# Residual plus a per-sample 64×64 matrix gathered by condition index

A Trainium2 kernel in raw Bass, and a series of changes to it. Each change is traced through the code, then its result is given.

Samples are laid out two per pair over 128 partitions; VectorE forms table row numbers from `condition`, a one-column matmul spreads them over the partitions, and a GpSimd gather fetches the weight rows. VectorE adds 1 on the diagonal of `gathered`, which supplies the residual, and transposes 32×32 blocks into `w_all`. TensorE then runs eight turns of four pairs: turns 0–3 use 64-row matmuls on `w_all`, turns 4–7 use 128-row block-diagonal weights in `w_diag`. Two sets of `product` alternate between turns and fill all eight PSUM banks; ScalarE and VectorE copy them to `y_sb`, and the sync queue stores from there. Semaphores order every step between engines, among them `x_loaded`, `w_gathered`, `w_ready`, `multiplied`, the two `moved_by_` counters and `stored`.

## The reference

~~~python
import numpy as np
import jax
import jax.numpy as jnp
def _softmax(x, axis=-1):
    return jax.nn.softmax(x, axis=axis)
def _gelu(x):
    return jax.nn.gelu(x, approximate=True)
def _silu(x):
    return jax.nn.silu(x)
def _sigmoid(x):
    return jax.nn.sigmoid(x)
def _layernorm(x, axis=-1, eps=1e-05):
    m = jnp.mean(x, axis=axis, keepdims=True)
    v = jnp.var(x, axis=axis, keepdims=True)
    return (x - m) / jnp.sqrt(v + eps)
def _scatter_add(tgt, idx, src, axis=0):
    return tgt.at[idx].add(src)
def _segment_sum(src, seg, n):
    return jax.ops.segment_sum(src, seg, n)
kernel_name = 'mk_cond_resid_d1_seqx_r4_102d6b'
def setup_inputs(seed: int=0):
    np.random.seed(seed)
    _w = jnp.asarray
    def _rec_inputs():
        import jax
        import jax.numpy as jnp
        _rk = jax.random.key(seed)
        x = -7.109e-05 + 0.9999 * jax.random.normal(jax.random.fold_in(_rk, 1), (64, 64, 512), jnp.float32)
        _lenS = 64 - jax.random.randint(jax.random.fold_in(_rk, 7), (64,), 0, max(1, 64 // 4) + 1, jnp.int32)
        _lenS2 = 64 - jax.random.randint(jax.random.fold_in(_rk, 8), (64,), 0, max(1, 64 // 4) + 1, jnp.int32)
        itok_B_1_198 = jax.random.randint(jax.random.fold_in(_rk, 11), (64,), 1, 199, jnp.int32)
        return (x, itok_B_1_198)
    x, itok_B_1_198 = _rec_inputs()
    def _L0_cond_setup():
        import jax, jax.numpy as jnp
        import numpy as np
        B, C, T = (128, 64, 512)
        S, D = (200, 64)
        key = jax.random.key(seed)
        k1, k2, k3 = jax.random.split(key, 3)
        x = jax.random.normal(k1, (B, C, T), dtype=jnp.float32)
        conditions = jax.random.randint(k2, (B,), 0, S, dtype=jnp.int64)
        weights = jax.random.normal(k3, (S, C, D), dtype=jnp.float32) / jnp.sqrt(jnp.float32(C))
        return {'x': x, 'conditions': conditions, 'weights': weights}
    _L0_cond_all = _L0_cond_setup()
    _L0_cond_in = {k: v for k, v in _L0_cond_all.items() if k in ('weights',)}
    del _L0_cond_all
    return {'x': x, 'itok_B_1_198': itok_B_1_198, 'L0_cond_weights': _L0_cond_in['weights']}
def reference(x, itok_B_1_198, L0_cond_weights):
    import jax
    import jax.numpy as jnp
    def _L0_cond_ref(x, conditions, weights):
        import jax, jax.numpy as jnp
        import numpy as np
        B, C, T = (128, 64, 512)
        S, D = (200, 64)
        w = weights[conditions]
        return jnp.einsum('bct,bcd->bdt', x, w)
    x = x + _L0_cond_ref(x, itok_B_1_198, L0_cond_weights)
    return x
_drawn_inputs = setup_inputs
def setup_inputs(seed=0):
    import zlib
    import numpy as np
    out = dict(_drawn_inputs(seed))
    spreads = {}
    factors = {}
    for name, (base, spread) in spreads.items():
        noise = np.random.default_rng([zlib.crc32(name.encode()), seed]).standard_normal(out[name].shape)
        drawn = base * np.exp(spread * noise) if base else spread * noise
        out[name] = jnp.asarray(drawn.astype(out[name].dtype))
    for name, factor in factors.items():
        out[name] = (out[name] * factor).astype(out[name].dtype)
    return out
~~~

## The kernel

This version passes the check below.

~~~python
import concourse.bass as bass
from concourse import mybir
from contextlib import ExitStack
PAIR = 2
def conditioned_residual_kernel(nc: bass.Bass, x: bass.AP, conditions: bass.AP, table: bass.AP, out: bass.AP):
    fp32 = mybir.dt.float32
    i32 = mybir.dt.int32
    ALU = mybir.AluOpType
    P, PAIRS, T = x.shape
    C = D = P // PAIR
    Q = 32
    K = C // Q
    TURNS = PAIRS // 4
    SETS = 2
    LAST = TURNS - 1
    TILED = TURNS // 2
    ctx = ExitStack()
    with ctx:
        def sbuf(name, shape, dtype):
            return ctx.enter_context(nc.sbuf_tensor(name, shape, dtype))
        def semaphore(name):
            return ctx.enter_context(nc.semaphore(name))
        x_sb = sbuf("x_sb", [P, PAIRS, T], fp32)
        y_sb = sbuf("y_sb", [P, PAIRS, T], fp32)
        condition = sbuf("condition", [1, PAIR, Q], i32)
        row_along = sbuf("row_along", [1, PAIR, K, Q], fp32)
        one = sbuf("one", [1, 1], fp32)
        zero = sbuf("zero", [P, 1], fp32)
        piece = sbuf("piece", [P, K], fp32)
        table_row = sbuf("table_row", [P, 1], i32)
        gathered = sbuf("gathered", [P, D * Q], fp32)
        w_all = sbuf("w_all", [P, D, PAIRS], fp32)
        w_diag = sbuf("w_diag", [P, PAIRS - 4 * TILED, PAIR * D], fp32)
        product = [[ctx.enter_context(nc.psum_tensor(f"product{s}_{h}", [P, 2, T], fp32)) for h in range(PAIR)]
                   for s in range(SETS)]
        x_loaded = [semaphore(f"x_loaded{turn}") for turn in range(TURNS)]
        condition_loaded = semaphore("condition_loaded")
        one_set = semaphore("one_set")
        zero_set = semaphore("zero_set")
        rows_along = semaphore("rows_along")
        rows_spread = semaphore("rows_spread")
        pieces_set = semaphore("pieces_set")
        rows_known = semaphore("rows_known")
        w_gathered = semaphore("w_gathered")
        identity_added = semaphore("identity_added")
        w_ready = semaphore("w_ready")
        w_zeroed = semaphore("w_zeroed")
        w_placed_by_act = semaphore("w_placed_by_act")
        w_placed_by_dve = semaphore("w_placed_by_dve")
        multiplied = semaphore("multiplied")
        moved_by_act = semaphore("moved_by_act")
        moved_by_dve = semaphore("moved_by_dve")
        stored = semaphore("stored")
        block = ctx.enter_context(nc.Block())
        def halves(h):
            return slice(h * C, (h + 1) * C)
        def pairs_of(turn):
            return slice(4 * turn, 4 * turn + 4)
        def round_of(turn, j):
            return slice(4 * turn + 2 * j, 4 * turn + 2 * j + 2)
        @block.sync
        def _(sp):
            for turn in range(TURNS):
                sp.dma_start(x_sb[:, pairs_of(turn), :], x[:, pairs_of(turn), :]).then_inc(x_loaded[turn], 16)
            for turn in range(LAST):
                sp.wait_ge(moved_by_act, turn + 1)
                sp.wait_ge(moved_by_dve, turn + 1)
                sp.dma_start(out[:, pairs_of(turn), :], y_sb[:, pairs_of(turn), :]).then_inc(stored, 16)
            for j in range(2):
                sp.wait_ge(moved_by_act, TURNS + j)
                sp.wait_ge(moved_by_dve, TURNS + j)
                sp.dma_start(out[:, round_of(LAST, j), :], y_sb[:, round_of(LAST, j), :]).then_inc(stored, 16)
            sp.wait_ge(stored, 16 * (TURNS + 1))
        @block.scalar
        def _(act):
            act.dma_start(condition[:, :, :], conditions).then_inc(condition_loaded, 16)
            act.wait_ge(zero_set, 1)
            for h in range(PAIR):
                nc.scalar.copy(w_diag[halves(h), :, (1 - h) * D:(2 - h) * D],
                               zero[halves(h), :].unsqueeze(2).to_broadcast([C, PAIRS - 4 * TILED, D])
                               ).then_inc(w_zeroed, 1)
            act.wait_ge(w_ready, 1)
            for turn in range(TURNS):
                if turn < TILED:
                    nc.scalar.copy(w_diag[halves(0), pairs_of(turn), 0:D],
                                   w_all[halves(0), :, pairs_of(TILED + turn)].rearrange("p d n -> p n d")
                                   ).then_inc(w_placed_by_act, 1)
                if turn < LAST:
                    act.wait_ge(multiplied, turn + 1)
                    nc.scalar.copy(y_sb[:, 4 * turn:4 * turn + 2, :], product[turn % SETS][0][:, :, :]
                                   ).then_inc(moved_by_act, 1)
            for j in range(2):
                act.wait_ge(multiplied, TURNS + j)
                nc.scalar.copy(y_sb[:, 4 * LAST + 2 * j, :], product[LAST % SETS][j][:, 0, :]).then_inc(moved_by_act, 1)
        @block.gpsimd
        def _(pool):
            for q in range(P // Q):
                nc.gpsimd.memset(piece[q * Q:(q + 1) * Q, 0:1], float(1 - q % K)).then_inc(pieces_set, 1)
            pool.wait_ge(rows_known, 1)
            nc.gpsimd.indirect_dma_start(gathered[:, :], None, table,
                                         bass.IndirectOffsetOnAxis(ap=table_row[:, 0:1], axis=0)
                                         ).then_inc(w_gathered, 16)
        @block.tensor
        def _(pe):
            pe.wait_ge(one_set, 1)
            pe.wait_ge(rows_along, K)
            nc.tensor.matmul(product[0][0][:, 0, 0:1], row_along[:, :, :, :].rearrange("one h k n -> one (h k n)"),
                             one[:, :], start=True, stop=True).then_inc(rows_spread, 1)
            pe.wait_ge(w_ready, 1)
            for turn in range(TURNS):
                pe.wait_ge(x_loaded[turn], 16)
                if turn >= SETS:
                    pe.wait_ge(moved_by_act, turn - SETS + 1)
                    pe.wait_ge(moved_by_dve, turn - SETS + 1)
                if turn == TILED:
                    pe.wait_ge(w_zeroed, 2)
                if turn >= TILED:
                    pe.wait_ge(w_placed_by_act, turn - TILED + 1)
                    pe.wait_ge(w_placed_by_dve, turn - TILED + 1)
                for j in range(2):
                    for g in range(2):
                        n = 4 * turn + 2 * j + g
                        if turn >= TILED:
                            product_of = nc.tensor.matmul(product[turn % SETS][j][:, g, :], w_diag[:, n - 4 * TILED, :],
                                                          x_sb[:, n, :], start=True, stop=True)
                            continue
                        for h in range(PAIR):
                            product_of = nc.tensor.matmul(product[turn % SETS][h][halves(g), j, :],
                                                          w_all[halves(h), :, n], x_sb[halves(h), n, :],
                                                          start=True, stop=True)
                    if turn == LAST or j == 1:
                        product_of.then_inc(multiplied, 1)
        @block.vector
        def _(dve):
            nc.vector.memset(zero[:, :], 0.0).then_inc(zero_set, 1)
            nc.vector.memset(one[:, :], 1.0).then_inc(one_set, 1)
            for q in range(P // Q):
                nc.vector.memset(piece[q * Q:(q + 1) * Q, 1:2], float(q % K)).then_inc(pieces_set, 1)
            dve.wait_ge(condition_loaded, 16)
            for k in range(K):
                nc.vector.tensor_scalar(row_along[:, :, k, :], condition[:, :, :], float(K), float(k), ALU.mult, ALU.add
                                        ).then_inc(rows_along, 1)
            dve.wait_ge(rows_spread, 1)
            nc.vector.tensor_copy(table_row[:, :], product[0][0][:, 0, 0:1]).then_inc(rows_known, 1)
            dve.wait_ge(pieces_set, 2 * (P // Q))
            dve.wait_ge(w_gathered, 16)
            diagonal = bass.AP(gathered, 0, [[D * Q, P], [Q + 1, Q], [Q * Q, K]])
            nc.vector.tensor_tensor(diagonal, diagonal, piece[:, :].unsqueeze(1).to_broadcast([P, Q, K]), ALU.add
                                    ).then_inc(identity_added, 1)
            dve.wait_ge(identity_added, 1)
            nc.vector.transpose(w_all[:, :, :], gathered[:, :].rearrange("p (d c) -> p d c", d=D)
                                ).then_inc(w_ready, 1)
            dve.wait_ge(w_ready, 1)
            for turn in range(LAST):
                if turn < TILED:
                    nc.vector.tensor_copy(w_diag[halves(1), pairs_of(turn), D:PAIR * D],
                                          w_all[halves(1), :, pairs_of(TILED + turn)].rearrange("p d n -> p n d")
                                          ).then_inc(w_placed_by_dve, 1)
                dve.wait_ge(multiplied, turn + 1)
                nc.vector.tensor_copy(y_sb[:, 4 * turn + 2:4 * turn + 4, :], product[turn % SETS][1][:, :, :]
                                      ).then_inc(moved_by_dve, 1)
            for j in range(2):
                dve.wait_ge(multiplied, TURNS + j)
                nc.vector.tensor_copy(y_sb[:, 4 * LAST + 2 * j + 1, :], product[LAST % SETS][j][:, 1, :]
                                      ).then_inc(moved_by_dve, 1)
def kernel(x, itok_B_1_198, L0_cond_weights):
    import numpy as np
    import concourse.bacc as bacc
    from concourse.bass_utils import run_bass_kernel_spmd
    nc = bacc.Bacc("TRN2", target_bir_lowering=False, num_devices=1)
    B, C, T = x.shape
    S, _, D = L0_cond_weights.shape
    Q = 32
    x_laid = np.asarray(x).reshape(B // PAIR, PAIR, C, T).transpose(1, 2, 0, 3).reshape(PAIR * C, B // PAIR, T)
    table = np.asarray(L0_cond_weights).reshape(S, C // Q, Q, D).transpose(0, 1, 3, 2).reshape(S * (C // Q), D * Q)
    arrays = {"x": np.ascontiguousarray(x_laid),
              "conditions": np.ascontiguousarray(np.asarray(itok_B_1_198).reshape(1, B // PAIR, PAIR).transpose(0, 2, 1)),
              "weights": np.ascontiguousarray(table)}
    args = [nc.dram_tensor(name, a.shape, mybir.dt.from_np(a.dtype), kind="ExternalInput").ap()
            for name, a in arrays.items()]
    out = nc.dram_tensor("out", x_laid.shape, mybir.dt.float32, kind="ExternalOutput").ap()
    conditioned_residual_kernel(nc, *args, out)
    result = run_bass_kernel_spmd(nc, [arrays], core_ids=[0])
    laid = np.asarray(result.results[0]["out"])
    tiled = laid[:, :B // 4].reshape(2, D, B // 16, PAIR, 2, T).transpose(2, 4, 0, 3, 1, 5).reshape(B // 2, D, T)
    whole = laid[:, B // 4:].reshape(PAIR, D, B // 4, T).transpose(2, 0, 1, 3).reshape(B // 2, D, T)
    return np.concatenate([tiled, whole])
~~~

## The check

Each version is built for the chip and then run in the instruction-level simulator with its race detector on. The run must end, and the outputs must be finite and agree with the reference within bounds. A version can fail by a data race (a PSUM bank conflict among them), a semaphore race, a deadlock, NaN or inf, wrong values, a read of memory that it has not written, or a refusal by the build. The simulator fills memory that was never written with NaN and refuses most reads of bytes that still belong to an earlier tile.

## Change 1, to the kernel above

~~~diff
--- before.py
+++ after.py
@@ -25,7 +25,6 @@
         condition = sbuf("condition", [1, PAIR, Q], i32)
         row_along = sbuf("row_along", [1, PAIR, K, Q], fp32)
         one = sbuf("one", [1, 1], fp32)
-        zero = sbuf("zero", [P, 1], fp32)
         piece = sbuf("piece", [P, K], fp32)
         table_row = sbuf("table_row", [P, 1], i32)
         gathered = sbuf("gathered", [P, D * Q], fp32)
@@ -36,7 +35,6 @@
         x_loaded = [semaphore(f"x_loaded{turn}") for turn in range(TURNS)]
         condition_loaded = semaphore("condition_loaded")
         one_set = semaphore("one_set")
-        zero_set = semaphore("zero_set")
         rows_along = semaphore("rows_along")
         rows_spread = semaphore("rows_spread")
         pieces_set = semaphore("pieces_set")
@@ -45,8 +43,7 @@
         identity_added = semaphore("identity_added")
         w_ready = semaphore("w_ready")
         w_zeroed = semaphore("w_zeroed")
-        w_placed_by_act = semaphore("w_placed_by_act")
-        w_placed_by_dve = semaphore("w_placed_by_dve")
+        w_placed = semaphore("w_placed")
         multiplied = semaphore("multiplied")
         moved_by_act = semaphore("moved_by_act")
         moved_by_dve = semaphore("moved_by_dve")
@@ -74,17 +71,14 @@
         @block.scalar
         def _(act):
             act.dma_start(condition[:, :, :], conditions).then_inc(condition_loaded, 16)
-            act.wait_ge(zero_set, 1)
-            for h in range(PAIR):
-                nc.scalar.copy(w_diag[halves(h), :, (1 - h) * D:(2 - h) * D],
-                               zero[halves(h), :].unsqueeze(2).to_broadcast([C, PAIRS - 4 * TILED, D])
-                               ).then_inc(w_zeroed, 1)
-            act.wait_ge(w_ready, 1)
             for turn in range(TURNS):
                 if turn < TILED:
-                    nc.scalar.copy(w_diag[halves(0), pairs_of(turn), 0:D],
-                                   w_all[halves(0), :, pairs_of(TILED + turn)].rearrange("p d n -> p n d")
-                                   ).then_inc(w_placed_by_act, 1)
+                    later = slice(4 * turn, 4 * turn + 4)
+                    act.wait_ge(w_ready, 1)
+                    for h in range(PAIR):
+                        nc.scalar.copy(w_diag[halves(h), later, h * D:(h + 1) * D],
+                                       w_all[halves(h), :, pairs_of(TILED + turn)].rearrange("p d n -> p n d")
+                                       ).then_inc(w_placed, 1)
                 if turn < LAST:
                     act.wait_ge(multiplied, turn + 1)
                     nc.scalar.copy(y_sb[:, 4 * turn:4 * turn + 2, :], product[turn % SETS][0][:, :, :]
@@ -96,6 +90,8 @@
         def _(pool):
             for q in range(P // Q):
                 nc.gpsimd.memset(piece[q * Q:(q + 1) * Q, 0:1], float(1 - q % K)).then_inc(pieces_set, 1)
+            pool.wait_ge(pieces_set, 2 * (P // Q))
+            nc.gpsimd.memset(w_diag[halves(1), :, 0:D], 0.0).then_inc(w_zeroed, 1)
             pool.wait_ge(rows_known, 1)
             nc.gpsimd.indirect_dma_start(gathered[:, :], None, table,
                                          bass.IndirectOffsetOnAxis(ap=table_row[:, 0:1], axis=0)
@@ -115,8 +111,7 @@
                 if turn == TILED:
                     pe.wait_ge(w_zeroed, 2)
                 if turn >= TILED:
-                    pe.wait_ge(w_placed_by_act, turn - TILED + 1)
-                    pe.wait_ge(w_placed_by_dve, turn - TILED + 1)
+                    pe.wait_ge(w_placed, PAIR * (turn - TILED + 1))
                 for j in range(2):
                     for g in range(2):
                         n = 4 * turn + 2 * j + g
@@ -132,7 +127,7 @@
                         product_of.then_inc(multiplied, 1)
         @block.vector
         def _(dve):
-            nc.vector.memset(zero[:, :], 0.0).then_inc(zero_set, 1)
+            nc.vector.memset(w_diag[halves(0), :, D:PAIR * D], 0.0).then_inc(w_zeroed, 1)
             nc.vector.memset(one[:, :], 1.0).then_inc(one_set, 1)
             for q in range(P // Q):
                 nc.vector.memset(piece[q * Q:(q + 1) * Q, 1:2], float(q % K)).then_inc(pieces_set, 1)
@@ -142,7 +137,6 @@
                                         ).then_inc(rows_along, 1)
             dve.wait_ge(rows_spread, 1)
             nc.vector.tensor_copy(table_row[:, :], product[0][0][:, 0, 0:1]).then_inc(rows_known, 1)
-            dve.wait_ge(pieces_set, 2 * (P // Q))
             dve.wait_ge(w_gathered, 16)
             diagonal = bass.AP(gathered, 0, [[D * Q, P], [Q + 1, Q], [Q * Q, K]])
             nc.vector.tensor_tensor(diagonal, diagonal, piece[:, :].unsqueeze(1).to_broadcast([P, Q, K]), ALU.add
@@ -150,12 +144,7 @@
             dve.wait_ge(identity_added, 1)
             nc.vector.transpose(w_all[:, :, :], gathered[:, :].rearrange("p (d c) -> p d c", d=D)
                                 ).then_inc(w_ready, 1)
-            dve.wait_ge(w_ready, 1)
             for turn in range(LAST):
-                if turn < TILED:
-                    nc.vector.tensor_copy(w_diag[halves(1), pairs_of(turn), D:PAIR * D],
-                                          w_all[halves(1), :, pairs_of(TILED + turn)].rearrange("p d n -> p n d")
-                                          ).then_inc(w_placed_by_dve, 1)
                 dve.wait_ge(multiplied, turn + 1)
                 nc.vector.tensor_copy(y_sb[:, 4 * turn + 2:4 * turn + 4, :], product[turn % SETS][1][:, :, :]
                                       ).then_inc(moved_by_dve, 1)
~~~

The change zeroes the unused quarters of `w_diag` with one GpSimd and one VectorE memset, gives ScalarE both placement copies under `w_placed`, and moves the `pieces_set` wait from VectorE to GpSimd. Two things are to be checked: whether every write of `piece` is ordered before the `tensor_tensor` that reads it, and whether `w_zeroed` and `w_placed` cover all of `w_diag` that each matmul reads.

`piece` gets eight memsets, four on GpSimd for column 0 and four on VectorE for column 1, each with `.then_inc(pieces_set, 1)`. `pool.wait_ge(pieces_set, 2 * (P // Q))` asks for 8, so it passes only when all eight have completed. GpSimd issues the gather behind that wait, the gather alone raises `w_gathered`, and VectorE waits for `w_gathered` at 16 before the `tensor_tensor`. Both columns are therefore written before the read.

Each pair of `w_diag` has four quarters. VectorE zeroes `halves(0)`, columns 64–127, and GpSimd zeroes `halves(1)`, columns 0–63; TensorE's `pe.wait_ge(w_zeroed, 2)` needs both. ScalarE writes the other two at `h * D:(h + 1) * D`, two increments of `w_placed` per four pairs. Turn 4 reads pairs 0–3 and waits for 2; turn 7 reads pairs 12–15 and waits for 8. ScalarE's queue is strict FIFO and its increments fire on completion, so each count covers the pairs its turn reads. All four quarters are in place at every matmul that reads `w_diag`.

Verdict: it passes the check.

Result: the version passed the check.

## Change 2, to the kernel above

~~~diff
--- before.py
+++ after.py
@@ -60,7 +60,9 @@
             return slice(4 * turn + 2 * j, 4 * turn + 2 * j + 2)
         @block.sync
         def _(sp):
-            for turn in range(TURNS):
+            for part in (slice(0, P // 8), slice(P // 8, P)):
+                sp.dma_start(x_sb[part, pairs_of(0), :], x[part, pairs_of(0), :]).then_inc(x_loaded[0], 16)
+            for turn in range(1, TURNS):
                 sp.dma_start(x_sb[:, pairs_of(turn), :], x[:, pairs_of(turn), :]).then_inc(x_loaded[turn], 16)
             for turn in range(LAST):
                 sp.wait_ge(moved_by_act, turn + 1)
@@ -108,7 +110,7 @@
                              one[:, :], start=True, stop=True).then_inc(rows_spread, 1)
             pe.wait_ge(w_ready, 1)
             for turn in range(TURNS):
-                pe.wait_ge(x_loaded[turn], 16)
+                pe.wait_ge(x_loaded[turn], 32 if turn == 0 else 16)
                 if turn >= SETS:
                     pe.wait_ge(moved_by_act, turn - SETS + 1)
                     pe.wait_ge(moved_by_dve, turn - SETS + 1)
~~~

The change splits the first turn's load of `x_sb` into two DMAs over partitions 0–15 and 16–127, both incrementing `x_loaded[0]`, and raises TensorE's wait for that turn to 32. Two things are to be checked: whether `x_loaded[0]` reaches 32 only after both DMAs have landed in full, and whether the two partition slices together cover all that turn 0's matmuls read.

The loop over `part` issues two DMAs, each with `.then_inc(x_loaded[0], 16)`, and the loop over later turns now starts at 1. So 32 is all that `x_loaded[0]` can ever receive. The Trainium skill, on its page "DMA: Bandwidth & Descriptors", says that only a DMA's full 16 means its data has landed, and that early increments of a second DMA can fill a lower count on a shared semaphore. TensorE's turn 0 waits for 32, the entire sum, so no share of either DMA can be missing, in whichever order they finish.

`P // 8` is 16, so the slices are partitions 0–15 and 16–127: 16 + 112 = 128 rows, with no gap and no overlap. Source and destination use the same `part` and the same pairs 0–3. Turn 0 reads `x_sb[halves(h), n, :]` for n from 0 to 3, which is partitions 0–63 and 64–127 of these pairs. All of it is loaded. Turns 1 to 7 keep one DMA and a wait of 16 each.

Verdict: it passes the check.

Result: the version passed the check.

## Change 3, on top of change 1

~~~diff
--- before.py
+++ after.py
@@ -13,6 +13,8 @@
     TURNS = PAIRS // 4
     SETS = 2
     LAST = TURNS - 1
+    LOADS = [(0, 0), (1, 1), (2, 2), (3, 3), (4, 5), (6, 7)]
+    STORES = [(0, 0), (1, 1), (2, 3), (4, 4), (5, 5), (6, 6)]
     TILED = TURNS // 2
     ctx = ExitStack()
     with ctx:
@@ -32,7 +34,7 @@
         w_diag = sbuf("w_diag", [P, PAIRS - 4 * TILED, PAIR * D], fp32)
         product = [[ctx.enter_context(nc.psum_tensor(f"product{s}_{h}", [P, 2, T], fp32)) for h in range(PAIR)]
                    for s in range(SETS)]
-        x_loaded = [semaphore(f"x_loaded{turn}") for turn in range(TURNS)]
+        x_loaded = {first: semaphore(f"x_loaded{first}") for first, _ in LOADS}
         condition_loaded = semaphore("condition_loaded")
         one_set = semaphore("one_set")
         rows_along = semaphore("rows_along")
@@ -51,23 +53,25 @@
         block = ctx.enter_context(nc.Block())
         def halves(h):
             return slice(h * C, (h + 1) * C)
-        def pairs_of(turn):
-            return slice(4 * turn, 4 * turn + 4)
+        def pairs_of(first, last):
+            return slice(4 * first, 4 * last + 4)
         def round_of(turn, j):
             return slice(4 * turn + 2 * j, 4 * turn + 2 * j + 2)
         @block.sync
         def _(sp):
-            for turn in range(TURNS):
-                sp.dma_start(x_sb[:, pairs_of(turn), :], x[:, pairs_of(turn), :]).then_inc(x_loaded[turn], 16)
-            for turn in range(LAST):
-                sp.wait_ge(moved_by_act, turn + 1)
-                sp.wait_ge(moved_by_dve, turn + 1)
-                sp.dma_start(out[:, pairs_of(turn), :], y_sb[:, pairs_of(turn), :]).then_inc(stored, 16)
+            for first, last in LOADS:
+                pairs = pairs_of(first, last)
+                sp.dma_start(x_sb[:, pairs, :], x[:, pairs, :]).then_inc(x_loaded[first], 16)
+            for first, last in STORES:
+                sp.wait_ge(moved_by_act, last + 1)
+                sp.wait_ge(moved_by_dve, last + 1)
+                pairs = pairs_of(first, last)
+                sp.dma_start(out[:, pairs, :], y_sb[:, pairs, :]).then_inc(stored, 16)
             for j in range(2):
                 sp.wait_ge(moved_by_act, TURNS + j)
                 sp.wait_ge(moved_by_dve, TURNS + j)
                 sp.dma_start(out[:, round_of(LAST, j), :], y_sb[:, round_of(LAST, j), :]).then_inc(stored, 16)
-            sp.wait_ge(stored, 16 * (TURNS + 1))
+            sp.wait_ge(stored, 16 * (len(STORES) + 2))
         @block.scalar
         def _(act):
             act.dma_start(condition[:, :, :], conditions).then_inc(condition_loaded, 16)
@@ -77,7 +81,7 @@
                     act.wait_ge(w_ready, 1)
                     for h in range(PAIR):
                         nc.scalar.copy(w_diag[halves(h), later, h * D:(h + 1) * D],
-                                       w_all[halves(h), :, pairs_of(TILED + turn)].rearrange("p d n -> p n d")
+                                       w_all[halves(h), :, pairs_of(TILED + turn, TILED + turn)].rearrange("p d n -> p n d")
                                        ).then_inc(w_placed, 1)
                 if turn < LAST:
                     act.wait_ge(multiplied, turn + 1)
@@ -104,7 +108,8 @@
                              one[:, :], start=True, stop=True).then_inc(rows_spread, 1)
             pe.wait_ge(w_ready, 1)
             for turn in range(TURNS):
-                pe.wait_ge(x_loaded[turn], 16)
+                if turn in x_loaded:
+                    pe.wait_ge(x_loaded[turn], 16)
                 if turn >= SETS:
                     pe.wait_ge(moved_by_act, turn - SETS + 1)
                     pe.wait_ge(moved_by_dve, turn - SETS + 1)
~~~

The change groups the loads and stores by the `LOADS` and `STORES` lists, keeps one `x_loaded` semaphore per load, and gives `pairs_of` a first and a last turn. Two things are to be checked: whether turns without their own `x_loaded` entry read only pairs that an earlier wait covers, and whether each store waits for every `y_sb` pair it sends and `stored` counts all stores.

`LOADS` has first turns 0, 1, 2, 3, 4 and 6, and these are the keys of `x_loaded`. `pairs_of(4, 5)` is pairs 16–23 and `pairs_of(6, 7)` is pairs 24–31. Turn 5 reads pairs 20–23; TensorE's wait at turn 4 is for the full 16 of the load that brings pairs 16–23, and it stands earlier in the same stream. Turn 7 reads pairs 28–31, which the wait at turn 6 covers in the same way. Every matmul's pair is behind a wait.

After turn t's copies, for t from 0 to 6, the two `moved_by_` counters stand at t + 1, ScalarE having written pairs 4t and 4t + 1, VectorE pairs 4t + 2 and 4t + 3. The store (2, 3) sends pairs 8–15 and waits for 4 on both; the other five send one turn and wait for that turn's count. Two more stores send pairs 28–29 and 30–31 behind counts 8 and 9. Eight stores give `stored` 128, and `16 * (len(STORES) + 2)` is 128. All 32 pairs are sent after they are written.

Verdict: it passes the check.

Result: the version passed the check.
